# Multi-head graph attention with adjacency-masked softmax, residual and layer normalisation

A Trainium2 kernel in raw Bass, and a series of changes to it. Each change is traced through the code, then its result is given.

The kernel runs 8 heads of 16 tiles of 128 query rows, 128 tiles in one software pipeline written out separately for the Sync, Tensor, Pool, Scalar and Vector engines. Projections and scores pass through a ring of six PSUM banks, and two further banks hold the attention-times-value products, with each operand split into a high and a low part. By the end of the first 16 trips the adjacency is turned, four pieces per tile, into an additive mask `m_sb`, which is stored to `m_dram` and loaded again for the later heads. Exponentials run on the Scalar engine, the transposed probabilities are shuffled by DMA, and the Vector engine adds each head's result onto the residual in `y_acc` before the layer normalisation. Only counting semaphores order the engines, and the wait values come from tables such as `nth_mark`, `by_pool` and `home`.

## The inputs

The reference program's inputs, by name, type and shape:

~~~text
x: float32 [2048, 256]
adj: float32 [2048, 2048]
L0_gnn_Wq: float32 [256, 2048]
L0_gnn_Wk: float32 [256, 2048]
L0_gnn_Wv: float32 [256, 2048]
L0_gnn_Wout: float32 [2048, 256]
~~~

## The kernel

This version passes the check below.

~~~python
from contextlib import ExitStack
import concourse.bass as bass
from concourse import mybir
F32 = mybir.dt.float32
F32R = mybir.dt.float32r
U8 = mybir.dt.uint8
I8 = mybir.dt.int8
ALU = mybir.AluOpType
ACT = mybir.ActivationFunctionType
AX_X = mybir.AxisListType.X
P = 128
BANK = 512
HI, LO = 0, 1
BIG = 2.0 ** 100
FLOOR = -1.0e6
NO_FLOOR = -(2.0 ** 120)
LOWEST = -3.0e38
EPS = 1e-5
QUAD, QUADS = 32, 4
LAG = 3
RING = 6
SLOTS = 5
LO_EVERY = 2
def graph_attention_layernorm(nc, x, adj, wq, wk, wv, wout, out):
    N, D = x.shape
    H = wq.shape[1] // D
    C = N // (N // H)
    R = N // H
    KC = D // P
    HALVES = R // P
    TILES = C * HALVES
    BANKS = N // BANK
    TPB = BANK // P
    CHUNKS = N // P
    ALL = H * TILES
    SCALE = float(D) ** -0.5
    assert C == H and KC == 2 and HALVES == 2 and BANKS == 4 and BANK == KC * R and TILES == 16
    with ExitStack() as ctx:
        def sem(name):
            return ctx.enter_context(nc.semaphore(name))
        def sbuf(name, shape, dt=F32, where=ctx):
            return where.enter_context(nc.sbuf_tensor(name, shape, dt))
        m_dram = nc.dram_tensor("m_dram", [TILES, P, N], F32, kind="Internal").ap()
        y_acc = sbuf("y_acc", [P, TILES, D])
        ident = sbuf("ident", [P, P])
        k_split = sbuf("k_split", [P, 2, KC, N], F32R)
        v_split = sbuf("v_split", [P, CHUNKS, 2, D], F32R)
        q_split = [sbuf(f"q_split{i}", [P, 2, KC, R], F32R) for i in range(2)]
        vt_split = [sbuf(f"vt_split{i}", [P, 2, KC, R], F32R) for i in range(2)]
        before = ExitStack()
        raw_places = []
        for i in range(SLOTS + 1):
            sbuf(f"high_place{i}", [P, KC, D], where=before)
            raw_places.append(sbuf(f"raw_w{i}", [P, KC, D], where=before))
        sbuf("high_place_x", [P, HALVES, D], where=before)
        raw_x = sbuf("raw_x", [P, HALVES, D], where=before)
        raw_slot, raw_wout = raw_places[:SLOTS], raw_places[SLOTS]
        before.close()
        w_slot = [sbuf(f"w_slot{i}", [P, 2, KC, D], F32R) for i in range(SLOTS)]
        w_out = sbuf("w_out", [P, 2, KC, D], F32R)
        x_t = sbuf("x_t", [P, 2, KC, R], F32R)
        m_sb = [sbuf(f"m_sb{i}", [P, N]) for i in range(2)]
        t_p = sbuf("t_p", [P, N])
        blocks = [sbuf(f"blocks{i}", [P, N]) for i in range(2)]
        p_turned = sbuf("p_turned", [P, N])
        p_split = [sbuf(f"p_split{i}", [P, 2, N], F32R) for i in range(2)]
        ONE_PLACE = TILES - 2
        adj_place = [blocks[1][:, i * BANK:(i + 1) * BANK] for i in range(BANKS)]
        def turned_place(tau):
            return blocks[(tau - ONE_PLACE + 1) % 2 if tau >= ONE_PLACE else 0]
        def turned_before(tau):
            return tau - 1 if tau < ONE_PLACE else tau - 2 if tau > ONE_PLACE else None
        small = sbuf("small", [P, 180])
        ACT_MARKS = (1, 2)
        big_count = sbuf("big_count", [P, len(ACT_MARKS)])
        def marked_by_act(a):
            return a // BANKS > 0 and a % BANKS in ACT_MARKS
        by_pool, by_dve = {}, {}
        for a in range(TILES * BANKS):
            t, q = divmod(a, BANKS)
            kind = by_pool if q in ((2,) if t == 0 else (1, 2, 3)) else by_dve
            kind[a] = len(kind) + 1
        nth_mark, nth_signed = {}, {}
        for a in range(TILES * BANKS):
            kind = nth_signed if marked_by_act(a) else nth_mark
            kind[a] = len(kind) + 1
        def mark_before(a):
            earlier = [e for e in by_pool if e < a and not marked_by_act(e) and e % BANKS % 2 == a % BANKS % 2]
            return max(earlier) if earlier else None
        zero_mark = [sbuf(f"zero_mark{i}", [P, BANK], U8) for i in range(3)]
        signs = sbuf("signs", [P, BANK], I8)
        taken = [0]
        def part_of_small(n):
            taken[0] += n
            return small[:, taken[0] - n:taken[0]]
        maxima = part_of_small(TILES * (BANKS + 1)).rearrange("p (t b) -> p t b", t=TILES)
        neg_max, row_sum, floor_exp, rdenom, count, no_mask = (part_of_small(TILES) for _ in range(6))
        chunk_count = part_of_small(BANKS)
        big = sbuf("big", [P, 1])
        ln = sbuf("ln", [P, 144])
        bn = ln[:, 0:6]
        mean_var = ln[:, 8:8 + 2 * TILES].rearrange("p (t s) -> p t s", s=2)
        var_eps, std, rstd, newton, inv = (ln[:, 64 + i * TILES:64 + (i + 1) * TILES] for i in range(5))
        y_bank = [ctx.enter_context(nc.psum_tensor(f"y_bank{i}", [P, BANK], F32)) for i in range(2)]
        bank = [ctx.enter_context(nc.psum_tensor(f"bank{i}", [P, BANK], F32)) for i in range(RING)]
        ident_filled, ident_ready = sem("ident_filled"), sem("ident_ready")
        x_loaded = sem("x_loaded")
        w_loaded = [sem(f"w_loaded{i}") for i in range(SLOTS)]
        w_hi, w_lo = sem("w_hi"), sem("w_lo")
        wout_loaded, wout_hi, wout_lo = sem("wout_loaded"), sem("wout_hi"), sem("wout_lo")
        y_loaded = [sem(f"y_loaded{i}") for i in range(2)]
        projected, proj_hi = sem("projected"), sem("proj_hi")
        scores_done = sem("scores_done")
        emptied = [sem(f"emptied{i}") for i in range(RING)]
        max_ready, exp_done, floor_done = sem("max_ready"), sem("exp_done"), sem("floor_done")
        turned = sem("turned")
        shuffled = [sem(f"shuffled{i}") for i in range(QUADS)]
        p_hi, p_lo = sem("p_hi"), sem("p_lo")
        denom_ready, rdenom_ready = sem("denom_ready"), sem("rdenom_ready")
        y_done, y_half, y_added = sem("y_done"), sem("y_half"), sem("y_added")
        adj_loaded = [sem(f"adj_loaded{i}") for i in range(4)]
        big_filled = sem("big_filled")
        signed, unscaled = sem("signed"), sem("unscaled")
        marked, m_scaled, m_by_pool, m_by_dve = sem("marked"), sem("m_scaled"), sem("m_by_pool"), sem("m_by_dve")
        counted, floor_part, floors = sem("counted"), sem("floor_part"), sem("floors")
        m_stored = [sem(f"m_stored{i}") for i in range(2)]
        m_loaded = [sem(f"m_loaded{i}") for i in range(2)]
        bn_ready, mv_ready, ln_var, ln_std = sem("bn_ready"), sem("mv_ready"), sem("ln_var"), sem("ln_std")
        ln_step, normed, stored = sem("ln_step"), sem("normed"), sem("stored")
        adj_rows = adj.rearrange("(f p c) j -> c f p j", f=HALVES, c=C)
        x_pairs = x.rearrange("(f p c) e -> c p f e", f=HALVES, c=C)
        out_tokens = out.rearrange("(f p c) e -> f p c e", f=HALVES, c=C)
        y_tokens = y_acc[:].rearrange("p (c f) e -> p f c e", f=HALVES)
        TERMS = [(a, b, k) for k in range(KC) for a, b in ((HI, HI), (HI, LO), (LO, HI))]
        home, nth, fills = {}, {}, [0] * RING
        def give_home(key):
            r = len(home) % RING
            fills[r] += 1
            home[key] = (r, fills[r])
            if key[0] != "s":
                nth[key] = len(nth)
        w_order = {}
        def in_order(key):
            give_home(key)
            if key[0] in ("k", "q", "vt"):
                w_order[key] = len(w_order)
        LAST_Q = 2 * (C - 2)
        TURN_X = LAST_Q + 1
        FIRST_V = {(0, 3): (("vt", 0), ("vt", 1)), (1, 0): (("v", 0), ("vt", 2)), (1, 1): (("v", 1), ("vt", 3)),
                   (1, 2): (("v", 2), ("vt", 4)), (1, 3): (("v", 3), ("vt", 5)), (2, 0): (("v", 4), ("vt", 6)),
                   (2, 1): (("v", 5), ("vt", 7)), (2, 2): (("v", 6),), (2, 3): (("v", 7),)}
        LATER_V = {(1, 2): (("vt", 0),), (1, 3): (("vt", 1),), (2, 0): (("v", 0), ("vt", 2), ("v", 1), ("vt", 3)),
                   (2, 1): (("v", 2), ("vt", 4)), (2, 2): (("v", 3), ("vt", 5)), (2, 3): (("v", 4), ("vt", 6)),
                   (3, 0): (("v", 5), ("vt", 7)), (3, 1): (("v", 6), ("v", 7))}
        FIRST_K = {(0, 0): (4, 5), (0, 1): (6, 7)}
        NEXT_K = {(TILES - 1, 0): (0,), (TILES - 1, 1): (1, 2), (TILES - 1, 2): (3, 4), (TILES - 1, 3): (5, 6)}
        def due(tau, b):
            h, t = divmod(tau, TILES)
            if h >= H:
                return
            for c in FIRST_K.get((t, b), ()) if h == 0 else ((C - 1,) if (t, b) == (0, 0) else ()):
                yield "k", h, c
            if t % 2 == 0 and t <= LAST_Q and b == (2 if tau == 0 else 1):
                yield "q", h, t // 2 + 1
            for kind, c in (LATER_V if h else FIRST_V).get((t, b), ()):
                yield kind, h, c
            if h + 1 < H:
                if (t, b) == (TURN_X, 3):
                    yield "x", h + 1
                if (t, b) == (TILES - 2, 2):
                    yield "q", h + 1, 0
                for c in NEXT_K.get((t, b), ()):
                    yield "k", h + 1, c
        def keys_due(tau):
            return tau % TILES == TILES - 1 and tau < ALL - 1
        START = (("k", 0, 0), ("k", 0, 1), ("q", 0, 0), ("k", 0, 2), ("k", 0, 3))
        in_order(("x", 0))
        for key in START:
            in_order(key)
        for tau in range(ALL):
            for b in range(BANKS):
                in_order(("s", tau, b))
                for key in due(tau, b):
                    in_order(key)
        w_keys = list(w_order)
        W_FROM = {"k": wk, "q": wq, "vt": wv}
        LAST_TILES = ALL - 2
        EARLY_NORM = TILES - 4
        NORM_PARTS = [slice(0, EARLY_NORM), slice(EARLY_NORM, TILES - 2), slice(TILES - 2, TILES)]
        FIRST_NORM = slice(0, 3)
        def q_slot(h, c):
            return q_split[(h * C + c) % 2]
        def halves(bank_ap):
            return bank_ap[:].rearrange("p (o r) -> p o r", o=2)
        def place_of(key, part):
            kind, h = key[0], key[1]
            if kind == "x":
                return x_t[:, part]
            if kind == "k":
                return k_split[:, part, :, key[2] * R:(key[2] + 1) * R]
            if kind == "q":
                return q_slot(h, key[2])[:, part]
            if kind == "vt":
                return vt_split[key[2] % 2][:, part]
            return v_split[:, key[2] * HALVES:(key[2] + 1) * HALVES, part, :]
        def w_of(key):
            return w_slot[w_order[key] % SLOTS]
        def w_columns(n):
            kind, _, c = w_keys[n]
            return W_FROM[kind].rearrange("(k p) n -> p k n", p=P)[:, :, c * D:(c + 1) * D]
        def rows_of(w, h):
            return w[h * R:(h + 1) * R, :].rearrange("(a p) e -> p a e", p=P)
        def quad(i):
            return slice(i * QUAD, (i + 1) * QUAD)
        def m_piece(a):
            t, q = divmod(a, BANKS)
            rows = BANK // C
            return m_sb[t % 2][:].rearrange("p (c r) -> p c r", c=C)[:, :, q * rows:(q + 1) * rows]
        def moved_by_sync(tau):
            return QUADS - 1 if tau < ALL - 1 else QUADS // 2
        def by_chunk(ap):
            return ap.rearrange("p (j i b) -> p j i b", i=QUADS, b=QUAD)
        with nc.Block() as block:
            @block.sync
            def _(sp):
                def load_x(h):
                    if h:
                        sp.wait_ge(projected, nth["q", h - 1, C - 1] + 1)
                    sp.dma_start(raw_x[:], rows_of(x, h)).then_inc(x_loaded, 16)
                def load_w(n):
                    sp.dma_start(raw_slot[n % SLOTS][:], w_columns(n)).then_inc(w_loaded[n % SLOTS], 16)
                def load_wout(h):
                    if h:
                        sp.wait_ge(projected, nth["v", h - 1, C - 1] + 1)
                    sp.dma_start(raw_wout[:], rows_of(wout, h)).then_inc(wout_loaded, 16)
                def m_of(a):
                    if a in by_pool:
                        sp.wait_ge(m_by_pool, by_pool[a])
                    else:
                        sp.wait_ge(m_by_dve, by_dve[a])
                def load_adj(t, q):
                    if t >= TILES:
                        return
                    if t:
                        m_of((t - 1) * BANKS + q)
                    sp.dma_start(adj_place[q], adj_rows[t // 2, t % 2][:, q * BANK:(q + 1) * BANK]
                                 ).then_inc(adj_loaded[q], 16)
                def store_m(t):
                    for a in (t * BANKS, t * BANKS + 2, t * BANKS + 3):
                        m_of(a)
                    if t >= 2:
                        sp.wait_ge(m_stored[t % 2], 16 * (t // 2))
                    sp.dma_start(m_dram[t], m_sb[t % 2][:]).then_inc(m_stored[t % 2], 16)
                def load_y(c):
                    if c >= 2:
                        sp.wait_ge(y_loaded[c % 2], 16 * (c // 2))
                    sp.dma_start(y_acc[:, c * HALVES:(c + 1) * HALVES], x_pairs[c]).then_inc(y_loaded[c % 2], 16)
                def shuffle(tau, i):
                    if i == 0:
                        sp.wait_ge(turned, tau + 1)
                    if tau:
                        sp.wait_ge(p_lo, 4 * (tau - 1) + i + 1)
                    for j in range(moved_by_sync(tau)):
                        sp.dma_start(p_turned[quad(j), i * BANK:(i + 1) * BANK],
                                     turned_place(tau)[quad(i), j * BANK:(j + 1) * BANK]).then_inc(shuffled[i], 16)
                load_x(0)
                load_w(1)
                load_adj(0, 0)
                load_w(2)
                load_w(3)
                load_adj(0, 1)
                load_w(4)
                load_adj(0, 2)
                load_adj(0, 3)
                load_wout(0)
                for q in range(BANKS):
                    load_adj(1, q)
                for tau in range(ALL + 1):
                    h, t = divmod(tau, TILES)
                    if h == 0:
                        store_m(t)
                        load_adj(t + 2, 0)
                        if t % 2:
                            load_y(t // 2)
                    for i in range(QUADS):
                        if tau:
                            shuffle(tau - 1, i)
                        if i == 1 and t == LAST_Q and h + 1 < H:
                            load_x(h + 1)
                    if h == 0:
                        for q in range(1, BANKS):
                            load_adj(t + 2, q)
                    if t == 5 and h + 1 < H:
                        load_wout(h + 1)
                def store_out(first, stop):
                    for f in range(HALVES):
                        sp.dma_start(out_tokens[f][:, first:stop], y_tokens[:, f, first:stop]).then_inc(stored, 16)
                sp.wait_ge(normed, EARLY_NORM)
                store_out(0, EARLY_NORM // HALVES)
                sp.wait_ge(normed, TILES - 2)
                store_out(EARLY_NORM // HALVES, C - 1)
                for t in range(TILES - 2, TILES):
                    sp.wait_ge(normed, t + 1)
                    sp.dma_start(out_tokens[t % 2][:, t // 2], y_tokens[:, t % 2, t // 2]).then_inc(stored, 16)
                sp.wait_ge(stored, 16 * 3 * HALVES)
            @block.tensor
            def _(pe):
                def own(key):
                    r, fill = home[key]
                    if fill > 1:
                        pe.wait_ge(emptied[r], fill - 1)
                    return bank[r]
                def wait_emptied(key):
                    r, fill = home[key]
                    pe.wait_ge(emptied[r], fill)
                def project(key, left, right):
                    dst = own(key)
                    for o in range(2):
                        for i, (a, b, k) in enumerate(TERMS):
                            mm = nc.tensor.matmul(dst[:, o * R:(o + 1) * R], left[:, a, k, o * P:(o + 1) * P],
                                                  right[:, b, k, :], start=(i == 0), stop=(i == len(TERMS) - 1))
                    mm.then_inc(projected, 1)
                def project_x(key):
                    wait_emptied(("x", key[1]))
                    pe.wait_ge(w_lo, w_order[key] + 1)
                    project(key, w_of(key), x_t)
                def project_v(key):
                    kind, h, c = key
                    pe.wait_ge(wout_lo, h + 1)
                    wait_emptied(("vt", h, c))
                    project(key, vt_split[c % 2], w_out)
                def turn_x(h):
                    dst = own(("x", h))
                    pe.wait_ge(x_loaded, 16 * (h + 1))
                    for kc in range(KC):
                        for f in range(HALVES):
                            mm = nc.tensor.transpose(dst[:, kc * R + f * P:kc * R + (f + 1) * P],
                                                     raw_x[:, f, kc * P:(kc + 1) * P], ident[:])
                    mm.then_inc(projected, 1)
                def scores(tau, b):
                    h, t = divmod(tau, TILES)
                    f = t % 2
                    dst = own(("s", tau, b))
                    q = q_slot(h, t // 2)
                    if b == 0 and f == 0:
                        wait_emptied(("q", h, t // 2))
                    if t == 0:
                        wait_emptied(("k", h, 2 * b))
                        wait_emptied(("k", h, 2 * b + 1))
                    for i, (a, kk, k) in enumerate(TERMS):
                        mm = nc.tensor.matmul(dst[:], q[:, a, k, f * P:(f + 1) * P],
                                              k_split[:, kk, k, b * BANK:(b + 1) * BANK],
                                              start=(i == 0), stop=(i == len(TERMS) - 1))
                    mm.then_inc(scores_done, 1)
                def values_hi(tau, g):
                    h, t = divmod(tau, TILES)
                    y = y_bank[tau % 2]
                    if g == 0:
                        pe.wait_ge(p_hi, 4 * (tau + 1))
                        if tau >= 2:
                            pe.wait_ge(y_added, tau - 1)
                    if t == 0:
                        wait_emptied(("v", h, 2 * g))
                        wait_emptied(("v", h, 2 * g + 1))
                    for j in range(TPB * g, TPB * (g + 1)):
                        nc.tensor.matmul(y[:], p_split[tau % 2][:, HI, j * P:(j + 1) * P],
                                         v_split[:, j].rearrange("p s d -> p (s d)"), start=(j == 0), stop=False)
                def values_lo(tau, first, last):
                    y = y_bank[tau % 2]
                    if first == 0:
                        pe.wait_ge(p_lo, 4 * (tau + 1))
                    for j in range(TPB * first, TPB * (last + 1)):
                        mm = nc.tensor.matmul(y[:, 0:D], p_split[tau % 2][:, LO, j * P:(j + 1) * P],
                                              v_split[:, j, HI], start=False, stop=(j == CHUNKS - 1))
                    if last == BANKS - 1:
                        mm.then_inc(y_done, 1)
                def values(tau, g):
                    values_hi(tau, g)
                    if tau % TILES == TILES - 1 and tau < ALL - 1:
                        values_lo(tau, g, g)
                    elif g % LO_EVERY == LO_EVERY - 1:
                        values_lo(tau, g + 1 - LO_EVERY, g)
                pe.wait_ge(ident_ready, 1)
                turn_x(0)
                for key in START:
                    project_x(key)
                for tau in range(ALL + LAG):
                    for g in range(BANKS):
                        if tau < ALL:
                            scores(tau, g)
                        if LAG <= tau < LAST_TILES or tau >= ALL:
                            values(tau - LAG, g)
                        for key in due(tau, g):
                            if key[0] == "x":
                                turn_x(key[1])
                            elif key[0] == "v":
                                project_v(key)
                            else:
                                project_x(key)
                    if LAST_TILES <= tau < ALL:
                        for g in range(BANKS):
                            values(tau - LAG, g)
            @block.gpsimd
            def _(pool):
                nc.gpsimd.memset(big[:], BIG).then_inc(big_filled, 1)
                nc.gpsimd.memset(t_p[:, 0:P], 1.0).then_inc(ident_filled, 1)
                pool.wait_ge(ident_filled, 1)
                nc.gpsimd.affine_select(out=ident[:], in_=t_p[:, 0:P], compare_op=ALU.is_equal, fill=0.0, base=0,
                                        pattern=[[-1, P]], channel_multiplier=1).then_inc(ident_ready, 1)
                split = [0]
                def lo_w(upto):
                    while split[0] < min(upto, len(w_keys)):
                        n = split[0]
                        split[0] = n + 1
                        w = w_slot[n % SLOTS]
                        pool.wait_ge(w_hi, n + 1)
                        nc.gpsimd.tensor_tensor(w[:, LO], raw_slot[n % SLOTS][:], w[:, HI].bitcast(F32),
                                                ALU.subtract).then_inc(w_lo, 1)
                def lo_wout(h):
                    pool.wait_ge(wout_hi, h + 1)
                    nc.gpsimd.tensor_tensor(w_out[:, LO], raw_wout[:], w_out[:, HI].bitcast(F32),
                                            ALU.subtract).then_inc(wout_lo, 1)
                def lo_p(tau, i):
                    hi, lo = (by_chunk(p_split[tau % 2][:, part])[:, :, i, :] for part in (HI, LO))
                    pool.wait_ge(p_hi, 4 * tau + i + 1)
                    nc.gpsimd.tensor_tensor(lo, p_turned[:, i * BANK:(i + 1) * BANK].rearrange(
                        "p (j b) -> p j b", b=QUAD), hi.bitcast(F32), ALU.subtract).then_inc(p_lo, 1)
                def add_adj(t, q):
                    a = t * BANKS + q
                    pool.wait_ge(m_scaled, by_pool[a])
                    adj_piece = adj_place[q].rearrange("p (r c) -> p c r", c=C)
                    if marked_by_act(a):
                        nc.gpsimd.tensor_tensor(m_piece(a), adj_piece, m_piece(a), ALU.subtract).then_inc(m_by_pool, 1)
                    else:
                        nc.gpsimd.tensor_tensor(m_piece(a), m_piece(a), adj_piece, ALU.add).then_inc(m_by_pool, 1)
                lo_w(3)
                for key in START:
                    lo_w(w_order[key] + 4)
                    if key == START[2]:
                        add_adj(0, 2)
                for tau in range(ALL + LAG):
                    t = tau % TILES
                    for b in range(BANKS):
                        if keys_due(tau) and b < 2:
                            for key in due(tau, b):
                                lo_w(w_order[key] + 3)
                        if 2 <= tau < ALL + 2 and b < 2:
                            lo_p(tau - 2, 2 * b)
                            if tau < ALL + 1:
                                lo_p(tau - 2, 2 * b + 1)
                        if tau + 1 < TILES and b:
                            add_adj(t + 1, b)
                        for key in due(tau, b):
                            if key in w_order:
                                lo_w(w_order[key] + 3)
                        if t == 0 and tau < ALL and b == (1 if tau == 0 else BANKS - 1):
                            lo_wout(tau // TILES)
            @block.scalar
            def _(act):
                split = [0]
                def hi_w(upto):
                    while split[0] < min(upto, len(w_keys)):
                        n = split[0]
                        split[0] = n + 1
                        w = w_slot[n % SLOTS]
                        act.wait_ge(w_loaded[n % SLOTS], 16 * (n // SLOTS + 1))
                        nc.scalar.activation(w[:, HI], raw_slot[n % SLOTS][:], ACT.Copy).then_inc(w_hi, 1)
                def load_w(n):
                    if n < len(w_keys):
                        if n >= SLOTS:
                            act.wait_ge(projected, nth[w_keys[n - SLOTS]] + 1)
                        act.dma_start(raw_slot[n % SLOTS][:], w_columns(n)).then_inc(w_loaded[n % SLOTS], 16)
                def hi_wout(h):
                    act.wait_ge(wout_loaded, 16 * (h + 1))
                    nc.scalar.activation(w_out[:, HI], raw_wout[:], ACT.Copy).then_inc(wout_hi, 1)
                def hi_of(key):
                    act.wait_ge(projected, nth[key] + 1)
                    nc.scalar.activation(place_of(key, HI), halves(bank[home[key][0]]), ACT.Copy,
                                         scale=SCALE / 2 if key[0] == "q" else 1.0).then_inc(proj_hi, 1)
                def exp_tile(tau):
                    t = tau % TILES
                    act.wait_ge(max_ready, tau + 1)
                    nc.scalar.activation(t_p[:], t_p[:], ACT.Exp, bias=neg_max[:, t:t + 1], scale=1.0,
                                         accum_out=row_sum[:, t:t + 1]).then_inc(exp_done, 1)
                    nc.scalar.activation(floor_exp[:, t:t + 1], maxima[:, t, BANKS:BANKS + 1], ACT.Exp,
                                         bias=neg_max[:, t:t + 1], scale=1.0).then_inc(floor_done, 1)
                def hi_p(tau, i):
                    if i == 0 and tau >= 2:
                        act.wait_ge(y_done, tau - 1)
                    act.wait_ge(shuffled[i], 64 * (tau + 1))
                    nc.scalar.activation(by_chunk(p_split[tau % 2][:, HI])[:, :, i, :],
                                         p_turned[:, i * BANK:(i + 1) * BANK].rearrange("p (j b) -> p j b", b=QUAD),
                                         ACT.Copy).then_inc(p_hi, 1)
                def sqrt_of(part, tiles):
                    act.wait_ge(ln_var, part + 1)
                    nc.scalar.activation(std[:, tiles], var_eps[:, tiles], ACT.Sqrt).then_inc(ln_std, 1)
                def load_m(tau):
                    if tau < TILES + 2:
                        act.wait_ge(m_stored[tau % 2], 16 * TILES // 2)
                    act.dma_start(m_sb[tau % 2][:], m_dram[tau % TILES]).then_inc(m_loaded[tau % 2], 16)
                def scale_mark(t, q):
                    a = t * BANKS + q
                    if t >= 2:
                        act.wait_ge(m_stored[t % 2], 16 * (t // 2))
                        act.wait_ge(max_ready, t - 1)
                    act.wait_ge(marked, nth_mark[a])
                    nc.scalar.activation(m_piece(a), zero_mark[q % 2][:].rearrange("p (r c) -> p c r", c=C), ACT.Copy,
                                         scale=-BIG).then_inc(m_scaled, 1)
                def mark_zeros(t, q):
                    a = t * BANKS + q
                    if t >= 2:
                        act.wait_ge(m_stored[t % 2], 16 * (t // 2))
                        act.wait_ge(max_ready, t - 1)
                    act.wait_ge(adj_loaded[q], 16 * (t + 1))
                    if nth_signed[a] > 1:
                        act.wait_ge(m_scaled, by_pool[max(e for e in nth_signed if e < a)])
                        act.wait_ge(counted, t)
                    nc.scalar.activation(signs[:], adj_place[q], ACT.Sign).then_inc(signed, 1)
                    act.wait_ge(signed, nth_signed[a])
                    nc.scalar.activation(m_piece(a), signs[:].bitcast(U8).rearrange("p (r c) -> p c r", c=C), ACT.Relu,
                                         scale=-BIG, bias=big[:],
                                         accum_out=big_count[:, ACT_MARKS.index(q):ACT_MARKS.index(q) + 1]
                                         ).then_inc(m_scaled, 1)
                def shuffle(tau, i):
                    if i == 0:
                        act.wait_ge(turned, tau + 1)
                    if tau:
                        act.wait_ge(p_lo, 4 * (tau - 1) + i + 1)
                    for j in range(moved_by_sync(tau), QUADS):
                        act.dma_start(p_turned[quad(j), i * BANK:(i + 1) * BANK],
                                      turned_place(tau)[quad(i), j * BANK:(j + 1) * BANK]).then_inc(shuffled[i], 16)
                def projected_of(tau, b):
                    for key in due(tau, b):
                        hi_of(key)
                        if key in w_order:
                            load_w(w_order[key] + SLOTS)
                            hi_w(w_order[key] + 3)
                act.wait_ge(big_filled, 1)
                load_w(0)
                hi_w(1)
                hi_of(("x", 0))
                hi_w(3)
                for key in START:
                    hi_of(key)
                    load_w(w_order[key] + SLOTS)
                    hi_w(w_order[key] + 4)
                    if key == START[2]:
                        scale_mark(0, 2)
                for tau in range(ALL + LAG):
                    h, t = divmod(tau, TILES)
                    if 1 <= tau <= ALL:
                        exp_tile(tau - 1)
                    if TILES <= tau + 1 < ALL:
                        load_m(tau + 1)
                    for b in range(BANKS):
                        if keys_due(tau) and b < 2:
                            projected_of(tau, b)
                        if 2 <= tau < ALL + 2 and b < 2:
                            hi_p(tau - 2, 2 * b)
                            hi_p(tau - 2, 2 * b + 1)
                        if tau + 1 < TILES and b == 1:
                            for q in ACT_MARKS:
                                mark_zeros(t + 1, q)
                        if tau + 1 < TILES and b and b not in ACT_MARKS:
                            scale_mark(t + 1, b)
                        if not (keys_due(tau) and b < 2):
                            projected_of(tau, b)
                        if tau == ALL and b == 1:
                            sqrt_of(0, NORM_PARTS[0])
                        if 1 <= tau <= ALL and b == 2:
                            for i in range(QUADS):
                                shuffle(tau - 1, i)
                        if t == 0 and tau < ALL and b == (1 if tau == 0 else BANKS - 1):
                            hi_wout(h)
                sqrt_of(1, NORM_PARTS[1])
                sqrt_of(2, NORM_PARTS[2])
            @block.vector
            def _(dve):
                def lo_of(key):
                    r = home[key][0]
                    dve.wait_ge(proj_hi, nth[key] + 1)
                    hi = place_of(key, HI).bitcast(F32)
                    if key[0] == "q":
                        nc.vector.scalar_tensor_tensor(out=place_of(key, LO), in0=halves(bank[r]), scalar=SCALE / 2,
                                                       in1=hi, op0=ALU.mult, op1=ALU.subtract
                                                       ).then_inc(emptied[r], 1)
                    else:
                        nc.vector.tensor_tensor(place_of(key, LO), halves(bank[r]), hi, ALU.subtract
                                                ).then_inc(emptied[r], 1)
                def score(tau, b):
                    r, t = home["s", tau, b][0], tau % TILES
                    dve.wait_ge(scores_done, BANKS * tau + b + 1)
                    if b == 0 and tau >= TILES:
                        dve.wait_ge(m_loaded[tau % 2], 16 * (tau // 2 - TILES // 2 + 1))
                    if b == 0 and tau:
                        dve.wait_ge(turned, tau)
                    if tau < TILES and b == 0:
                        dve.wait_ge(m_by_pool, max(n for a, n in by_pool.items() if a // BANKS == tau))
                        dve.wait_ge(m_by_dve, max(n for a, n in by_dve.items() if a // BANKS == tau))
                    nc.vector.tensor_tensor_reduce(out=t_p[:, b * BANK:(b + 1) * BANK], in0=bank[r][:],
                                                   in1=m_sb[tau % 2][:, b * BANK:(b + 1) * BANK], scale=2.0,
                                                   scalar=LOWEST, op0=ALU.add, op1=ALU.max,
                                                   accum_out=maxima[:, t, b:b + 1]).then_inc(emptied[r], 1)
                def row_max(tau):
                    t = tau % TILES
                    for b in range(BANKS):
                        r, fill = home["s", tau, b]
                        dve.wait_ge(emptied[r], fill)
                    if tau < TILES:
                        dve.wait_ge(floors, tau + 1)
                    nc.vector.tensor_reduce(neg_max[:, t:t + 1], maxima[:, t], AX_X, ALU.max,
                                            negate=True).then_inc(max_ready, 1)
                def turn(tau):
                    if tau and turned_before(tau) is not None:
                        for i in range(QUADS):
                            dve.wait_ge(shuffled[i], 64 * (turned_before(tau) + 1))
                    elif tau:
                        dve.wait_ge(m_by_pool, len(by_pool))
                        dve.wait_ge(m_by_dve, len(by_dve))
                    dve.wait_ge(exp_done, tau + 1)
                    nc.vector.transpose(turned_place(tau)[:].rearrange("p (q j b) -> p j q b", q=QUADS, b=QUAD),
                                        t_p[:].rearrange("p (j q b) -> p j q b", q=QUADS, b=QUAD)
                                        ).then_inc(turned, 1)
                def denominator(tau):
                    t = tau % TILES
                    dve.wait_ge(floor_done, tau + 1)
                    nc.vector.tensor_scalar(row_sum[:, t:t + 1], floor_exp[:, t:t + 1], count[:, t:t + 1],
                                            row_sum[:, t:t + 1], ALU.mult, ALU.add).then_inc(denom_ready, 1)
                    dve.wait_ge(denom_ready, tau + 1)
                    nc.vector.reciprocal(rdenom[:, t:t + 1], row_sum[:, t:t + 1]).then_inc(rdenom_ready, 1)
                def add_y(tau):
                    t = tau % TILES
                    y = y_acc[:, t, :]
                    if tau < TILES and t % HALVES == 0:
                        dve.wait_ge(y_loaded[t // HALVES % 2], 16 * (t // HALVES // 2 + 1))
                    dve.wait_ge(rdenom_ready, tau + 1)
                    dve.wait_ge(y_done, tau + 1)
                    nc.vector.scalar_tensor_tensor(out=y, in0=y_bank[tau % 2][:, 0:D], scalar=rdenom[:, t:t + 1], in1=y,
                                                   op0=ALU.mult, op1=ALU.add).then_inc(y_half, 1)
                    dve.wait_ge(y_half, tau + 1)
                    nc.vector.scalar_tensor_tensor(out=y, in0=y_bank[tau % 2][:, D:2 * D], scalar=rdenom[:, t:t + 1],
                                                   in1=y, op0=ALU.mult, op1=ALU.add).then_inc(y_added, 1)
                def sum_counts(t):
                    if t:
                        dve.wait_ge(m_scaled, by_pool[t * BANKS + ACT_MARKS[-1]])
                        nc.vector.tensor_scalar(chunk_count[:, ACT_MARKS[0]:ACT_MARKS[-1] + 1], big_count[:],
                                                1.0 / BIG, None, ALU.mult).then_inc(unscaled, 1)
                        dve.wait_ge(unscaled, t)
                    dve.wait_ge(marked, max(n for e, n in nth_mark.items() if e // BANKS == t))
                    nc.vector.tensor_reduce(count[:, t:t + 1], chunk_count, AX_X, ALU.add).then_inc(counted, 1)
                    dve.wait_ge(counted, t + 1)
                    nc.vector.tensor_scalar(no_mask[:, t:t + 1], count[:, t:t + 1], 0.0, NO_FLOOR,
                                            ALU.is_equal, ALU.mult).then_inc(floor_part, 1)
                    dve.wait_ge(floor_part, t + 1)
                    nc.vector.tensor_scalar(maxima[:, t, BANKS:BANKS + 1], no_mask[:, t:t + 1], FLOOR, None,
                                            ALU.add).then_inc(floors, 1)
                def build(t, q):
                    a = t * BANKS + q
                    if marked_by_act(a):
                        return
                    mark = zero_mark[q % 2 if a in by_pool else 2]
                    dve.wait_ge(adj_loaded[q], 16 * (t + 1))
                    if t:
                        dve.wait_ge(counted, t)
                    if a in by_pool and mark_before(a) is not None:
                        dve.wait_ge(m_scaled, by_pool[mark_before(a)])
                    if a in by_dve and by_dve[a] > 1:
                        dve.wait_ge(m_by_dve, by_dve[a] - 1)
                    nc.vector.tensor_scalar(mark[:], adj_place[q], 0.0, None, ALU.is_equal, ALU.add,
                                            accum_out=chunk_count[:, q:q + 1]).then_inc(marked, 1)
                    if a in by_dve:
                        if t >= 2:
                            dve.wait_ge(m_stored[t % 2], 16 * (t // 2))
                        dve.wait_ge(marked, nth_mark[a])
                        nc.vector.scalar_tensor_tensor(
                            out=m_piece(a), in0=mark[:].rearrange("p (r c) -> p c r", c=C), scalar=-BIG,
                            in1=adj_place[q].rearrange("p (r c) -> p c r", c=C),
                            op0=ALU.mult, op1=ALU.add).then_inc(m_by_dve, 1)
                    if a == BANKS - 1:
                        sum_counts(t)
                def moments(t):
                    dve.wait_ge(y_added, (H - 1) * TILES + t + 1)
                    if t:
                        dve.wait_ge(mv_ready, t)
                    nc.vector.bn_stats(bn, y_acc[:, t, :]).then_inc(bn_ready, 1)
                    dve.wait_ge(bn_ready, t + 1)
                    nc.vector.bn_aggr(mean_var[:, t, :], bn).then_inc(mv_ready, 1)
                def all_vars(part, tiles):
                    dve.wait_ge(mv_ready, tiles.stop)
                    nc.vector.tensor_scalar(var_eps[:, tiles], mean_var[:, tiles, 1], EPS, None,
                                            ALU.add).then_inc(ln_var, 1)
                def inverse_std(part, tiles):
                    dve.wait_ge(ln_std, part + 1)
                    nc.vector.reciprocal(rstd[:, tiles], std[:, tiles]).then_inc(ln_step, 1)
                    dve.wait_ge(ln_step, 5 * part + 1)
                    nc.vector.tensor_tensor(newton[:, tiles], rstd[:, tiles], rstd[:, tiles],
                                            ALU.mult).then_inc(ln_step, 1)
                    dve.wait_ge(ln_step, 5 * part + 2)
                    nc.vector.tensor_tensor(inv[:, tiles], newton[:, tiles], var_eps[:, tiles],
                                            ALU.mult).then_inc(ln_step, 1)
                    dve.wait_ge(ln_step, 5 * part + 3)
                    nc.vector.tensor_scalar(newton[:, tiles], inv[:, tiles], -0.5, 1.5, ALU.mult,
                                            ALU.add).then_inc(ln_step, 1)
                    dve.wait_ge(ln_step, 5 * part + 4)
                    nc.vector.tensor_tensor(inv[:, tiles], newton[:, tiles], rstd[:, tiles],
                                            ALU.mult).then_inc(ln_step, 1)
                    dve.wait_ge(ln_step, 5 * part + 5)
                def normalise(tiles):
                    for t in range(tiles.start, tiles.stop):
                        nc.vector.tensor_scalar(y_acc[:, t, :], y_acc[:, t, :], mean_var[:, t, 0:1], inv[:, t:t + 1],
                                                ALU.subtract, ALU.mult).then_inc(normed, 1)
                def lo_p(tau, i):
                    hi, lo = (by_chunk(p_split[tau % 2][:, part])[:, :, i, :] for part in (HI, LO))
                    dve.wait_ge(p_hi, 4 * tau + i + 1)
                    nc.vector.tensor_tensor(lo, p_turned[:, i * BANK:(i + 1) * BANK].rearrange(
                        "p (j b) -> p j b", b=QUAD), hi.bitcast(F32), ALU.subtract).then_inc(p_lo, 1)
                lo_of(("x", 0))
                for q in range(BANKS):
                    build(0, q)
                    lo_of(START[q])
                lo_of(START[BANKS])
                for tau in range(ALL + LAG + 1):
                    t = tau % TILES
                    if tau == ALL:
                        turn(tau - 1)
                    if tau > LAG:
                        add_y(tau - LAG - 1)
                        if tau - LAG - 1 >= (H - 1) * TILES:
                            moments((tau - LAG - 1) % TILES)
                    if 1 <= tau < TILES:
                        sum_counts(tau)
                    if tau + 1 < TILES:
                        build(t + 1, 0)
                    if 1 <= tau < ALL:
                        turn(tau - 1)
                    for b in range(BANKS):
                        if tau < ALL:
                            score(tau, b)
                            if b == 0 and tau:
                                denominator(tau - 1)
                            if b == BANKS - 1:
                                row_max(tau)
                            if tau + 1 < TILES and b < BANKS - 1:
                                build(t + 1, b + 1)
                        for key in due(tau, b):
                            lo_of(key)
                    if tau == ALL - 1:
                        all_vars(0, NORM_PARTS[0])
                    if tau == ALL:
                        denominator(tau - 1)
                        inverse_std(0, NORM_PARTS[0])
                    if tau == ALL + 1:
                        normalise(FIRST_NORM)
                        lo_p(ALL - 1, 1)
                        lo_p(ALL - 1, 3)
                        all_vars(1, NORM_PARTS[1])
                        normalise(slice(FIRST_NORM.stop, EARLY_NORM))
                        inverse_std(1, NORM_PARTS[1])
                        normalise(NORM_PARTS[1])
                all_vars(2, NORM_PARTS[2])
                inverse_std(2, NORM_PARTS[2])
                normalise(NORM_PARTS[2])
_INS = ["x", "adj", "L0_gnn_Wq", "L0_gnn_Wk", "L0_gnn_Wv", "L0_gnn_Wout"]
def kernel(**inputs):
    import numpy as _np
    import concourse.bacc as _bacc
    from concourse.bass_utils import run_bass_kernel_spmd as _run
    nc = _bacc.Bacc("TRN2", target_bir_lowering=False, num_devices=1)
    arrays, args = {}, []
    for name in _INS:
        a = _np.ascontiguousarray(inputs[name])
        arrays[f"in_{name}_dram"] = a
        args.append(nc.dram_tensor(f"in_{name}_dram", a.shape, mybir.dt.from_np(a.dtype), kind="ExternalInput").ap())
    args.append(nc.dram_tensor("out_0_dram", inputs["x"].shape, F32, kind="ExternalOutput").ap())
    graph_attention_layernorm(nc, *args)
    r = _run(nc, [arrays], core_ids=[0])
    return r.results[0]["out_0_dram"]
~~~

## The check

Each version is built for the chip and then run in the instruction-level simulator with its race detector on. The run must end, and the outputs must be finite and agree with the reference within bounds. A version can fail by a data race (a PSUM bank conflict among them), a semaphore race, a deadlock, NaN or inf, wrong values, a read of memory that it has not written, or a refusal by the build. The simulator fills memory that was never written with NaN and refuses most reads of bytes that still belong to an earlier tile.

## Change 1, to the kernel above

~~~diff
--- before.py
+++ after.py
@@ -71,7 +71,7 @@
         def turned_before(tau):
             return tau - 1 if tau < ONE_PLACE else tau - 2 if tau > ONE_PLACE else None
         small = sbuf("small", [P, 180])
-        ACT_MARKS = (1, 2)
+        ACT_MARKS = (1, 2, 3)
         big_count = sbuf("big_count", [P, len(ACT_MARKS)])
         def marked_by_act(a):
             return a // BANKS > 0 and a % BANKS in ACT_MARKS
@@ -641,11 +641,6 @@
                     nc.vector.scalar_tensor_tensor(out=y, in0=y_bank[tau % 2][:, D:2 * D], scalar=rdenom[:, t:t + 1],
                                                    in1=y, op0=ALU.mult, op1=ALU.add).then_inc(y_added, 1)
                 def sum_counts(t):
-                    if t:
-                        dve.wait_ge(m_scaled, by_pool[t * BANKS + ACT_MARKS[-1]])
-                        nc.vector.tensor_scalar(chunk_count[:, ACT_MARKS[0]:ACT_MARKS[-1] + 1], big_count[:],
-                                                1.0 / BIG, None, ALU.mult).then_inc(unscaled, 1)
-                        dve.wait_ge(unscaled, t)
                     dve.wait_ge(marked, max(n for e, n in nth_mark.items() if e // BANKS == t))
                     nc.vector.tensor_reduce(count[:, t:t + 1], chunk_count, AX_X, ALU.add).then_inc(counted, 1)
                     dve.wait_ge(counted, t + 1)
@@ -657,6 +652,15 @@
                 def build(t, q):
                     a = t * BANKS + q
                     if marked_by_act(a):
+                        if q == max(ACT_MARKS):
+                            dve.wait_ge(m_scaled, by_pool[a])
+                            if t:
+                                dve.wait_ge(counted, t)
+                            nc.vector.tensor_scalar(chunk_count[:, ACT_MARKS[0]:ACT_MARKS[-1] + 1], big_count[:],
+                                                    1.0 / BIG, None, ALU.mult).then_inc(unscaled, 1)
+                            dve.wait_ge(unscaled, t)
+                        if q == BANKS - 1:
+                            sum_counts(t)
                         return
                     mark = zero_mark[q % 2 if a in by_pool else 2]
                     dve.wait_ge(adj_loaded[q], 16 * (t + 1))
@@ -671,13 +675,20 @@
                     if a in by_dve:
                         if t >= 2:
                             dve.wait_ge(m_stored[t % 2], 16 * (t // 2))
-                        dve.wait_ge(marked, nth_mark[a])
+                        dve.wait_ge(marked, a + 1)
                         nc.vector.scalar_tensor_tensor(
                             out=m_piece(a), in0=mark[:].rearrange("p (r c) -> p c r", c=C), scalar=-BIG,
                             in1=adj_place[q].rearrange("p (r c) -> p c r", c=C),
                             op0=ALU.mult, op1=ALU.add).then_inc(m_by_dve, 1)
-                    if a == BANKS - 1:
-                        sum_counts(t)
+                    if q == BANKS - 1:
+                        dve.wait_ge(marked, a + 1)
+                        nc.vector.tensor_reduce(count[:, t:t + 1], chunk_count, AX_X, ALU.add).then_inc(counted, 1)
+                        dve.wait_ge(counted, t + 1)
+                        nc.vector.tensor_scalar(no_mask[:, t:t + 1], count[:, t:t + 1], 0.0, NO_FLOOR,
+                                                ALU.is_equal, ALU.mult).then_inc(floor_part, 1)
+                        dve.wait_ge(floor_part, t + 1)
+                        nc.vector.tensor_scalar(maxima[:, t, BANKS:BANKS + 1], no_mask[:, t:t + 1], FLOOR, None,
+                                                ALU.add).then_inc(floors, 1)
                 def moments(t):
                     dve.wait_ge(y_added, (H - 1) * TILES + t + 1)
                     if t:
@@ -727,8 +738,6 @@
                         add_y(tau - LAG - 1)
                         if tau - LAG - 1 >= (H - 1) * TILES:
                             moments((tau - LAG - 1) % TILES)
-                    if 1 <= tau < TILES:
-                        sum_counts(tau)
                     if tau + 1 < TILES:
                         build(t + 1, 0)
                     if 1 <= tau < ALL:
~~~

The change has the Scalar engine also mark each later tile's fourth piece, moves the floor computation from `sum_counts` at the tile's start into `build`, and rewrites two `marked` waits as `a + 1`. Two things are to be checked: whether `marked` can reach `a + 1` at every such wait in `build`, and whether `chunk_count` holds only tile `t`'s own counts when `count` is reduced.

`marked` is raised only by the `tensor_scalar` in `build`, on the Vector engine, for pieces that `marked_by_act` rejects. Tile 0 raises it four times. With `ACT_MARKS = (1, 2, 3)` a later tile raises it once, for piece 0. Tile 0 asks for 1, 2 and 4, and tile 1's piece 0, with `a` = 4, asks for 5; all are met. Tile 2's piece 0 has `a` = 8 and asks for 9, while its own mark is the sixth.

In `chunk_count`, column 0 and the rescaled columns 1 to 3 are both written after `counted` reaches `t`, and `unscaled` at `t` precedes the reduction. That place holds.

The first one does not. `build(2, 0)` is issued in Vector trip 1, and every further mark stands behind its wait. `score(1, 0)` stands there too, so its bank is never emptied. The Tensor engine needs that bank for `scores(1, 2)` and stops. `projected` stays at 17, the Scalar engine holds in `hi_of` for `("v", 0, 2)`, and its next `hi_w` is not reached. Pool's `lo_w` waits for it. Nothing can move.

Verdict: it deadlocks.

Result: the version deadlocked.

~~~text
DeadlockException: Deadlock detected!
simulate(): machine quiescent with 33 timeline(s) still parked — deadlock:
  core 0 I-14673: parked on SemWait { wait: SyncWait { sync_type: semaphore, id: 108, ant_name: Some("w_hi"), wait_mode: sem_ge_imm, wait_value: Some(17), wait_reg: None }, receive_overhead_ns: 35 }
  core 0 I-14675: parked on DeviceAcquire { device: Engine { engine: Pool, component: WAIT_STAGE }, role: OTHER, parts: DeviceParts { mask: 65535, mode: 0 } }
  core 0 I-14677: parked on DeviceAcquire { device: Engine { engine: Pool, component: WAIT_STAGE }, role: OTHER, parts: DeviceParts { mask: 65535, mode: 0 } }
  core 0 I-14679: parked on DeviceAcquire { device: Engine { engine: Pool, component: WAIT_STAGE }, role: OTHER, parts: DeviceParts { mask: 65535, mode: 0 } }
[cut]
~~~

## Change 2, to the kernel above

~~~diff
--- before.py
+++ after.py
@@ -71,7 +71,7 @@
         def turned_before(tau):
             return tau - 1 if tau < ONE_PLACE else tau - 2 if tau > ONE_PLACE else None
         small = sbuf("small", [P, 180])
-        ACT_MARKS = (1, 2)
+        ACT_MARKS = (1, 2, 3)
         big_count = sbuf("big_count", [P, len(ACT_MARKS)])
         def marked_by_act(a):
             return a // BANKS > 0 and a % BANKS in ACT_MARKS
@@ -641,11 +641,6 @@
                     nc.vector.scalar_tensor_tensor(out=y, in0=y_bank[tau % 2][:, D:2 * D], scalar=rdenom[:, t:t + 1],
                                                    in1=y, op0=ALU.mult, op1=ALU.add).then_inc(y_added, 1)
                 def sum_counts(t):
-                    if t:
-                        dve.wait_ge(m_scaled, by_pool[t * BANKS + ACT_MARKS[-1]])
-                        nc.vector.tensor_scalar(chunk_count[:, ACT_MARKS[0]:ACT_MARKS[-1] + 1], big_count[:],
-                                                1.0 / BIG, None, ALU.mult).then_inc(unscaled, 1)
-                        dve.wait_ge(unscaled, t)
                     dve.wait_ge(marked, max(n for e, n in nth_mark.items() if e // BANKS == t))
                     nc.vector.tensor_reduce(count[:, t:t + 1], chunk_count, AX_X, ALU.add).then_inc(counted, 1)
                     dve.wait_ge(counted, t + 1)
@@ -657,6 +652,15 @@
                 def build(t, q):
                     a = t * BANKS + q
                     if marked_by_act(a):
+                        if q == max(ACT_MARKS):
+                            dve.wait_ge(m_scaled, by_pool[a])
+                            if t:
+                                dve.wait_ge(counted, t)
+                            nc.vector.tensor_scalar(chunk_count[:, ACT_MARKS[0]:ACT_MARKS[-1] + 1], big_count[:],
+                                                    1.0 / BIG, None, ALU.mult).then_inc(unscaled, 1)
+                            dve.wait_ge(unscaled, t)
+                        if q == BANKS - 1:
+                            sum_counts(t)
                         return
                     mark = zero_mark[q % 2 if a in by_pool else 2]
                     dve.wait_ge(adj_loaded[q], 16 * (t + 1))
@@ -676,7 +680,7 @@
                             out=m_piece(a), in0=mark[:].rearrange("p (r c) -> p c r", c=C), scalar=-BIG,
                             in1=adj_place[q].rearrange("p (r c) -> p c r", c=C),
                             op0=ALU.mult, op1=ALU.add).then_inc(m_by_dve, 1)
-                    if a == BANKS - 1:
+                    if q == BANKS - 1:
                         sum_counts(t)
                 def moments(t):
                     dve.wait_ge(y_added, (H - 1) * TILES + t + 1)
@@ -727,8 +731,6 @@
                         add_y(tau - LAG - 1)
                         if tau - LAG - 1 >= (H - 1) * TILES:
                             moments((tau - LAG - 1) % TILES)
-                    if 1 <= tau < TILES:
-                        sum_counts(tau)
                     if tau + 1 < TILES:
                         build(t + 1, 0)
                     if 1 <= tau < ALL:
~~~

The change has the Scalar engine also mark piece 3 of each later tile, and moves the `big_count` rescaling and the `sum_counts` call into `build` at the last piece. Two things are to be checked: whether `m_scaled` reaches `by_pool[a]` without needing Vector work queued behind that wait in `build`, and whether `big_count` and `chunk_count` stay unchanged until tile `t`'s reads of them finish.

`build(t, 3)` is issued in Vector trip `t - 1` at `b = 2` and waits for `by_pool[a]`, which is 3t + 1. `m_scaled` gets one increment from `scale_mark(0, 2)` and three per later tile from `mark_zeros`, in the order 1, 2, 3: exactly 3t + 1. The Scalar engine issues these in trip `t - 1` at `b == 1`. They need `max_ready` at `t - 1` and `counted` at `t`, both raised by the end of Vector trip `t - 2`, for `t >= 2` the stored mask of tile `t - 2`, and `adj_loaded[q]`, which follows the same piece of tile `t - 1`. Ahead of them stand `exp_tile(t - 2)`, `hi_p` of tile `t - 3`, and projections whose banks were released six homes earlier. All the Vector work this takes precedes the wait.

A `big_count` column is rewritten by `mark_zeros(t + 1, q)` only after `counted` reaches `t + 1`. That reduction follows `unscaled` at `t`, so the rescaling has finished reading. In `chunk_count`, piece 0's mark and the rescaling of columns 1 to 3 both wait for `counted` at `t`. `sum_counts(t)` then waits for `marked` at `t + 4`, the number of marks through tile `t`. Both places hold.

Verdict: it passes the check.

Result: the version passed the check.

## Change 3, to the kernel above

~~~diff
--- before.py
+++ after.py
@@ -676,8 +676,15 @@
                             out=m_piece(a), in0=mark[:].rearrange("p (r c) -> p c r", c=C), scalar=-BIG,
                             in1=adj_place[q].rearrange("p (r c) -> p c r", c=C),
                             op0=ALU.mult, op1=ALU.add).then_inc(m_by_dve, 1)
-                    if a == BANKS - 1:
-                        sum_counts(t)
+                    if q == BANKS - 1:
+                        dve.wait_ge(marked, a + 1)
+                        nc.vector.tensor_reduce(count[:, t:t + 1], chunk_count, AX_X, ALU.add).then_inc(counted, 1)
+                        dve.wait_ge(counted, t + 1)
+                        nc.vector.tensor_scalar(no_mask[:, t:t + 1], count[:, t:t + 1], 0.0, NO_FLOOR,
+                                                ALU.is_equal, ALU.mult).then_inc(floor_part, 1)
+                        dve.wait_ge(floor_part, t + 1)
+                        nc.vector.tensor_scalar(maxima[:, t, BANKS:BANKS + 1], no_mask[:, t:t + 1], FLOOR, None,
+                                                ALU.add).then_inc(floors, 1)
                 def moments(t):
                     dve.wait_ge(y_added, (H - 1) * TILES + t + 1)
                     if t:
@@ -727,8 +734,6 @@
                         add_y(tau - LAG - 1)
                         if tau - LAG - 1 >= (H - 1) * TILES:
                             moments((tau - LAG - 1) % TILES)
-                    if 1 <= tau < TILES:
-                        sum_counts(tau)
                     if tau + 1 < TILES:
                         build(t + 1, 0)
                     if 1 <= tau < ALL:
~~~

The change drops both calls to `sum_counts` and computes `count`, `no_mask` and the floor column of `maxima` inside `build` at each tile's last piece. Two things are to be checked: whether columns 1 and 2 of `chunk_count` hold tile `t`'s counts when `count` is reduced, and whether `marked` can reach `a + 1` at that point for every tile.

For pieces 1 and 2 of a later tile, `mark_zeros` leaves the count times `BIG` in `big_count`. Only `sum_counts` copies it to `chunk_count`, and after the diff nobody calls `sum_counts`. `build` returns early for those pieces, so columns 1 and 2 are written for tile 0 alone. Every later reduction would take tile 0's counts there, which is a fault.

`marked` is raised once per `build` that does not return early: four times for tile 0, then twice per tile, for pieces 0 and 3. Tile 0's last piece has `a` = 3 and asks for 4, which is met. Tile 1's last piece has `a` = 7 and asks for 8, while its own mark is the sixth. The next mark belongs to `build(2, 0)`, later in the same Vector queue.

This wait stands in Vector trip 0 at `b = 2`, ahead of `score(0, 3)` and `row_max(0)`. `max_ready` stays 0, and the Scalar engine holds in `exp_tile(0)` for 1. Its later `hi_w` calls are not reached, so Pool holds in `lo_w`. The stale columns are never read for tile 1, because that reduction lies behind the wait: the kernel deadlocks first.

Verdict: it deadlocks.

Result: the version deadlocked.

~~~text
DeadlockException: Deadlock detected!
simulate(): machine quiescent with 28 timeline(s) still parked — deadlock:
  core 0 I-14665: parked on SemWait { wait: SyncWait { sync_type: semaphore, id: 108, ant_name: Some("w_hi"), wait_mode: sem_ge_imm, wait_value: Some(15), wait_reg: None }, receive_overhead_ns: 35 }
  core 0 I-14667: parked on DeviceAcquire { device: Engine { engine: Pool, component: WAIT_STAGE }, role: OTHER, parts: DeviceParts { mask: 65535, mode: 0 } }
  core 0 I-14669: parked on DeviceAcquire { device: Engine { engine: Pool, component: WAIT_STAGE }, role: OTHER, parts: DeviceParts { mask: 65535, mode: 0 } }
  core 0 I-14671: parked on DeviceAcquire { device: Engine { engine: Pool, component: WAIT_STAGE }, role: OTHER, parts: DeviceParts { mask: 65535, mode: 0 } }
[cut]
~~~

## Change 4, to the kernel above

~~~diff
--- before.py
+++ after.py
@@ -428,11 +428,8 @@
                 def add_adj(t, q):
                     a = t * BANKS + q
                     pool.wait_ge(m_scaled, by_pool[a])
-                    adj_piece = adj_place[q].rearrange("p (r c) -> p c r", c=C)
-                    if marked_by_act(a):
-                        nc.gpsimd.tensor_tensor(m_piece(a), adj_piece, m_piece(a), ALU.subtract).then_inc(m_by_pool, 1)
-                    else:
-                        nc.gpsimd.tensor_tensor(m_piece(a), m_piece(a), adj_piece, ALU.add).then_inc(m_by_pool, 1)
+                    nc.gpsimd.tensor_tensor(m_piece(a), m_piece(a), adj_place[q].rearrange("p (r c) -> p c r", c=C),
+                                            ALU.add).then_inc(m_by_pool, 1)
                 lo_w(3)
                 for key in START:
                     lo_w(w_order[key] + 4)
~~~

The change removes the `marked_by_act` branch from `add_adj`, so that every Pool piece is formed in place as `m_piece(a)` plus the adjacency piece. Two things are to be checked: whether both `scale_mark` and `mark_zeros` leave in `m_piece(a)` a term of the sign that an add requires, and whether `m_scaled` at `by_pool[a]` orders each piece's write before the in-place add.

`scale_mark` writes `zero_mark` times `-BIG`, so a missing edge holds -2^100 and an add is right. `mark_zeros` computes `ACT.Relu` with `scale=-BIG` and `bias=big[:]`. A zero sign gives +2^100; a sign of 1, or -1 read as 255 through `bitcast(U8)`, gives 0. For pieces 1 and 2 of tiles 1 to 15 the term is therefore positive, and the add makes a missing edge +2^100 instead of -2^100.

`m_scaled` is raised once for tile 0 and three times per later tile. The Scalar engine issues pieces 1 and 2 at `b == 1` and piece 3 at `b` = 3, the order in which `by_pool` numbers them. Pool's wait for `by_pool[a]` therefore follows the write of its own piece, and the order holds.

The sign decides. `score` doubles the sum, so any row with a missing edge in those pieces has a maximum of 2^101. There the score itself is lost to rounding and `ACT.Exp` gives 1, while every real edge gives 0. The softmax spreads its weight evenly over the masked columns of those pieces: finite, but wrong. `m_dram` carries the same mask to all later heads.

Verdict: it gives wrong values.

Result: the version gave wrong values.

~~~text
output 0 (2048, 256): relative error 6.070e-01 (under 2e-2 is asked for); farthest at (310, 101): -1.600689172744751 for 1.8976142406463623
~~~
